# A change to a kernel

A Trainium2 kernel in Tile. Each change is traced through the code before it is run; then its result is given, and at the end why.

## The inputs

From the reference program:

~~~python
kernel_name = 'mk_adj_resnorm_d2_adj_256_4917a7'
_drawn_inputs = setup_inputs
def setup_inputs(seed: int = 0):
    np.random.seed(seed)
    _w = jnp.asarray
    def _rec_inputs():
        import jax
        import jax.numpy as jnp
        _gk = jax.random.key(seed)
        x = -0.0002928 + 1 * jax.random.normal(jax.random.fold_in(_gk, 1), (8, 2048, 256), jnp.float32)
        _a = jax.random.bernoulli(jax.random.fold_in(_gk, 2), 0.00390625, (2048, 2048))
        _a = jnp.logical_or(_a, jnp.swapaxes(_a, -1, -2))
        _a = jnp.logical_or(_a, jnp.eye(2048, dtype=bool))
        adj = _a.astype(jnp.int32)
        return x, adj
    x, adj = _rec_inputs()
    def _L0_gnn_setup():
        import jax, jax.numpy as jnp
        import numpy as np
        ALPHA = 0.2
        NEG_INF = -1000000000000.0
        key = jax.random.key(seed)
        k1, k2, k3, k4, k5 = jax.random.split(key, 5)
        B, N, C_in, C_out = (8, 2048, 256, 256)
        inp = jax.random.normal(k1, (B, N, C_in), dtype=jnp.float32)
        adj = jax.random.randint(k2, (N, N), 0, 2, dtype=jnp.int32)
        limit = 1.414 * np.sqrt(6.0 / (C_in + C_out))
        W1 = jax.random.uniform(k3, (C_in, C_out), jnp.float32, -limit, limit)
        W2 = jax.random.uniform(k4, (C_in, C_out), jnp.float32, -limit, limit)
        W3 = jax.random.uniform(k5, (C_in, C_out), jnp.float32, -limit, limit)
        return {'inp': inp, 'adj': adj, 'W1': W1, 'W2': W2, 'W3': W3}
    _L0_gnn_all = _L0_gnn_setup()
    _L0_gnn_in = {k: v for k, v in _L0_gnn_all.items() if k in ('W1', 'W2', 'W3', )}
    del _L0_gnn_all
    def _L1_gnn_setup():
        import jax, jax.numpy as jnp
        import numpy as np
        IN_DIM = 256
        OUT_DIM = 64
        NUM_HEADS = 4
        ALPHA = 0.2
        NEG_INF = -9000000000000000.0
        key = jax.random.key(seed)
        k1, k2, k3, k4 = jax.random.split(key, 4)
        B, N = (4, 2048)
        h = jax.random.normal(k1, (B, N, IN_DIM), dtype=jnp.float32)
        adj = jax.random.randint(k2, (N, N), 0, 2, dtype=jnp.int32)
        W = jax.random.normal(k3, (IN_DIM, NUM_HEADS * OUT_DIM), dtype=jnp.float32) * (1.0 / np.sqrt(IN_DIM))
        a = jax.random.normal(k4, (2 * OUT_DIM,), dtype=jnp.float32) * (1.0 / np.sqrt(2 * OUT_DIM))
        return {'h': h, 'adj': adj, 'W': W, 'a': a}
    _L1_gnn_all = _L1_gnn_setup()
    _L1_gnn_in = {k: v for k, v in _L1_gnn_all.items() if k in ('W', 'a', )}
    del _L1_gnn_all
    return {
        "x": x,
        "adj": adj,
        "L0_gnn_W1": _L0_gnn_in["W1"],
        "L0_gnn_W2": _L0_gnn_in["W2"],
        "L0_gnn_W3": _L0_gnn_in["W3"],
        "L1_gnn_W": _L1_gnn_in["W"],
        "L1_gnn_a": _L1_gnn_in["a"],
    }
def setup_inputs(seed=0):
    import zlib
    import numpy as np
    out = dict(_drawn_inputs(seed))
    spreads = {}
    factors = {}
    for name, (base, spread) in spreads.items():
        noise = np.random.default_rng([zlib.crc32(name.encode()), seed]).standard_normal(out[name].shape)
        drawn = base * np.exp(spread * noise) if base else spread * noise
        out[name] = jnp.asarray(drawn.astype(out[name].dtype))
    for name, factor in factors.items():
        out[name] = (out[name] * factor).astype(out[name].dtype)
    return out
~~~

## The kernel

This version passes the check below. Parts that the changes do not touch are left out, as marked.

~~~python
import math
from collections import deque
from contextlib import ExitStack
from functools import partial
from heapq import heappop, heappush
import concourse.bass as bass
import concourse.tile as tile
from concourse import mybir
from concourse.bass import ts
from concourse.masks import make_identity
from concourse._compat import with_exitstack
F32 = mybir.dt.float32
BF16 = mybir.dt.bfloat16
I32 = mybir.dt.int32
I16 = mybir.dt.int16
I8 = mybir.dt.int8
AF = mybir.ActivationFunctionType
ALU = mybir.AluOpType
AX = mybir.AxisListType
PSUM = bass.MemoryType.PSUM
AT = bass.IndirectOffsetOnAxis
P = 128
ALPHA = 0.2
EPS = 1e-5
H = 4
D = 64
MASKED = -127.0
DOWN = 2.0**-60
UP = 2.0**60
LOWEST = -3.0e38
SLOTS = (36, 24, 22, 21, 20, 19, 19, 18, 17, 17, 16, 15, 15, 14, 13, 12)
CHUNK = 2
RING = 16
SPLIT = 16
LEAD = 5
LATE = 6
SLACK = 9
AHEAD = 2
BLOCKS = 24
SHARE = 5
FAR = float(2**16)
class Weights:
    def __init__(self, nc, const, tmp, ps_tile, w1, w2, w3, wq, a, C, tag):
        KC = C // P
        self.ident = const.tile([P, P], F32, tag="ident", name=f"{tag}ident")
        make_identity(nc, self.ident)
        self.mhalf = const.tile([P, 1], F32, tag="mhalf", name=f"{tag}mhalf")
        nc.gpsimd.memset(self.mhalf, -0.5)
        self.roots = const.tile([P, 2], F32, tag="roots", name=f"{tag}roots")
        nc.gpsimd.memset(self.roots[:, 0:1], EPS)
        nc.gpsimd.memset(self.roots[:, 1:2], -math.log(2.0) / 3.0)
        self.w3 = const.tile([P, KC, C], F32, tag="w3", name=f"{tag}w3_sb")
        self.sqs = const.tile([P, KC, C + 3 * H], F32, tag="wqs", name=f"{tag}wqs")
        self.wqs = self.sqs[:, :, H:]
        self.A = const.tile([P, KC, C], F32, tag="A", name=f"{tag}A")
        a_bc = const.tile([P, 2 * D], F32, tag="a_bc", name=f"{tag}a_bc")
        w12 = tmp.tile([P, 2, KC, C], F32, tag="t", name=f"{tag}w12")
        for t, src in ((w12[:, 0], w1), (w12[:, 1], w2), (self.w3, w3)):
            nc.scalar.dma_start(t, src.rearrange("(k p) d -> p k d", p=P))
        nc.scalar.dma_start(self.wqs[:, :, :C], wq.rearrange("(k p) d -> p k d", p=P))
        nc.scalar.dma_start(a_bc, a.rearrange("(o d) -> o d", o=1).to_broadcast([P, 2 * D]))
        self.given = w12, a_bc
        self.of = nc, tmp, ps_tile, C, tag
    def products(self):
        nc, tmp, ps_tile, C, tag = self.of
        w12, a_bc = self.given
        KC = C // P
        wT = tmp.tile([P, 2, KC, C], F32, tag="t", name=f"{tag}wT")
        for i in range(2):
            pt = ps_tile(f"{tag}ps_w{i}")
            ptv = pt[:, : KC * C].rearrange("p (k d) -> p k d", k=KC)
            for kd in range(KC):
                for kc in range(KC):
# ... lines 74 to 88 left out
        for k in range(KC):
            for j in range(2):
                prod = tmp.tile([P, H, D], F32, tag="t", name=f"{tag}wa_{k}_{j}")
# ... lines 92 to 101 left out
    def rows_of(self, nc, const, j, C):
        self.wd = const.tile([P, C // P, P], F32, tag="wd", name="wd")
        nc.gpsimd.memset(self.wd, 0.0)
        for k in range(C // P):
            nc.vector.tensor_copy(
                self.wd[:, k, :].rearrange("p (h r) -> p h r", h=H)[:, :, 0],
                self.wqs[:, k, C + (1 - j) * H : C + (2 - j) * H],
            )
@with_exitstack
def fast_path(
    ctx: ExitStack,
    tc: tile.TileContext,
    x: bass.AP,
    adj: bass.AP,
    w1: bass.AP,
    w2: bass.AP,
    w3: bass.AP,
    wq: bass.AP,
    a: bass.AP,
    out: bass.AP,
    flag: bass.AP,
):
    nc = tc.nc
    B, N, C = x.shape
    NT = N // P
    KC = C // P
    HB = B // 2
    HC = HB * C
    MOST = 2 + max(SPLIT - 1, SLOTS[0] // 2)
    HG = HB * H
    HW = HC // 2
    CD = C + H
    QW = 2 * CD
    offs = [sum(SLOTS[:t]) for t in range(NT)]
    total = sum(SLOTS)
    const = ctx.enter_context(tc.tile_pool(name="const", bufs=1))
    ring = ctx.enter_context(tc.tile_pool(name="ring", bufs=RING))
    xop = ctx.enter_context(tc.tile_pool(name="xown", bufs=2))
    xrp = ctx.enter_context(tc.tile_pool(name="xres", bufs=3))
    gp = ctx.enter_context(tc.tile_pool(name="g", bufs=2))
    wp = ctx.enter_context(tc.tile_pool(name="wide", bufs=4))
    qp = ctx.enter_context(tc.tile_pool(name="q", bufs=1))
    hsp = ctx.enter_context(tc.tile_pool(name="hs", bufs=1))
    ep = ctx.enter_context(tc.tile_pool(name="e", bufs=3))
    dp = ctx.enter_context(tc.tile_pool(name="diag", bufs=4))
    sp = ctx.enter_context(tc.tile_pool(name="small", bufs=4))
    ps = ctx.enter_context(tc.tile_pool(name="ps", bufs=4, space=PSUM))
    psa = ctx.enter_context(tc.tile_pool(name="psa", bufs=4, space=PSUM))
    def ps_tile(name):
        return ps.tile([P, 512], F32, tag="ps", name=name)
    def acc_tile(name):
        return psa.tile([P, 512], F32, tag="acc", name=name)
    def ring_tile(name):
        return ring.tile([P, CHUNK * 2 * QW], F32, tag="ring", name=name)
    def wide_tile(name):
        return wp.tile([P, 2 * QW], F32, tag="t", name=name)
    def gather(dst, table, index):
        nc.gpsimd.indirect_dma_start(
            out=dst, out_offset=None, in_=table, in_offset=AT(ap=index, axis=0),
            bounds_check=table.shape[0] - 1, oob_is_err=False,
        )
    def scatter(group, table, index, src):
        nc.gpsimd.engine_nop()
        ins = nc.gpsimd.indirect_dma_start(
            out=table, out_offset=AT(ap=index, axis=0), in_=src, in_offset=None
        )
        tc.declare_no_dep(ins.ins, group=group, reason="no row is written twice")
        tc.add_to_no_dep_group(group, ins.ins)
    xg = [tc.dram_tile([N, HC], F32, name=f"xg_{h}") for h in range(2)]
    edges = tc.dram_tile([N, N], I16, name="edges")
    x1s = [tc.dram_tile([N, HC], F32, name=f"x1s_{h}") for h in range(2)]
    qg = [tc.dram_tile([N, 2 * QW], F32, name=f"qg_{h}") for h in range(2)]
    own_d = [tc.dram_tile([N, HG], F32, name=f"own_{h}") for h in range(2)]
# ... lines 175 to 179 left out
    ident = w.ident
    twice = const.tile([P, 64], F32, tag="twice", name="twice")
# ... lines 182 to 187 left out
    count = xrp.tile([P, N], I16, tag="xr", name="count")
    nc.gpsimd.iota(count, pattern=[[1, N]], base=1, channel_multiplier=0)
    ids = const.tile([P, NT], F32, tag="ids", name="ids")
# ... lines 191 to 193 left out
    meta = gp.tile([P, NT, 8], F32, tag="g", name="meta")
    nc.gpsimd.memset(meta, 0.0)
    ones = const.tile([P, P], F32, tag="ones", name="ones")
    nc.gpsimd.memset(ones, 1.0)
    deg = const.tile([P, NT], F32, tag="deg", name="deg")
    junk = hsp.tile([P, N], BF16, tag="hs", name="junk")
    def numbered(r):
        v = r.bitcast(I16)[:, :N]
        nc.vector.scalar_tensor_tensor(v, r[:, :N].bitcast(I32), 0.0, count, ALU.is_gt, ALU.mult)
        return v
# ... lines 204 to 211 left out
    key = const.tile([P, NT], F32, tag="key", name="key")
    nc.vector.scalar_tensor_tensor(key, deg, float(N), ids, ALU.mult, ALU.subtract)
    nkey = const.tile([P, NT], F32, tag="nkey", name="nkey")
# ... lines 215 to 227 left out
    rank = const.tile([P, NT], F32, tag="rank", name="rank")
    ranki = const.tile([P, NT], I32, tag="ranki", name="ranki")
    sign = const.tile([P, NT // 2], F32, tag="sign", name="sign")
# ... lines 231 to 253 left out
    ranked = const.tile([P, 2, NT], F32, tag="ranked", name="ranked")
    for i in range(2):
        pm = ps_tile(f"ps_meta_{i}")[:, :NT]
        nc.tensor.transpose(
            pm, metas.rearrange("t (p n) -> t n p", n=8)[:, i, :], ident[:NT, :NT]
        )
        nc.vector.tensor_copy(ranked[:, i, :], pm)
    order = const.tile([P, NT], I32, tag="order", name="order")
    nc.vector.tensor_copy(order, ranked[:, 0, :])
    degs = ranked[:, 1, :]
    orderR = const.tile([P, NT, 2], I32, tag="orderR", name="orderR")
    orderP = const.tile([P, NT, 2], I32, tag="orderP", name="orderP")
    half = const.tile([P, NT, 2], F32, tag="half", name="half")
    oidx = const.tile([P, 2, 2, NT, 2], I32, tag="oidx", name="oidx")
    idx = const.tile([P, total], I32, tag="idx", name="idx")
    neg = const.tile([P, total], F32, tag="neg", name="neg")
    nc.vector.tensor_scalar(
        half.rearrange("p t r -> p (t r)"),
        ids[:, 0:1].to_broadcast([P, 2 * NT]), 63.5, None, ALU.is_gt,
    )
    for r in range(2):
        rr = slice(64 * r, 64 * r + 64)
        pr = ps_tile(f"ps_half_{r}")[:, :NT]
        for c in range(2):
            nc.tensor.matmul(
                pr[64 * c : 64 * c + 64],
                lhsT=ident[rr, rr],
                rhs=ranked[rr, 0, :],
                start=True,
                stop=True,
                tile_position=(64 * r, 64 * c),
            )
        nc.vector.tensor_copy(orderR[:, :, r], pr)
    nc.vector.scalar_tensor_tensor(orderP, orderR, 2.0, half, ALU.mult, ALU.add)
    setup.__exit__(None, None, None)
    ctx.enter_context(tc.manual_schedule(engines={mybir.EngineType.Pool}))
    def checks():
        worst = wide_tile("worst")[:, :P]
        nc.gpsimd.memset(worst, 0.0)
        bad = const.tile([P, NT + 3], F32, tag="bad", name="bad")
        found, known = bad[:, NT + 1 : NT + 2], bad[:, NT + 2 : NT + 3]
        nc.vector.tensor_scalar(bad[:, :NT], degs, 0.5, None, ALU.is_lt)
        listless = wide_tile("listless")[:, :total]
        nc.vector.tensor_scalar(listless, neg, 0.0, 0.0, ALU.is_lt, ALU.add, accum_out=found)
        nc.vector.tensor_reduce(known, degs, AX.X, ALU.add)
        nc.vector.tensor_tensor(known, known, found, ALU.add)
        nc.vector.tensor_scalar(bad[:, NT : NT + 1], known, float(total), None, ALU.not_equal)
        nc.vector.tensor_reduce(worst[:, 0:1], bad[:, : NT + 1], AX.X, ALU.max)
        yield
        pb = ps_tile("ps_bad")
        nc.tensor.transpose(pb[:, :P], worst, ident)
        yield
        most = const.tile([P, 1], F32, tag="most", name="most")
        nc.vector.tensor_reduce(most[0:1, :], pb[0:1, :P], AX.X, ALU.max)
        nc.vector.tensor_copy(flag, most[0:1, :])
        yield
        nc.vector.scalar_tensor_tensor(half, half, 2.0 * N, orderR, ALU.mult, ALU.add)
        for h in range(2):
            for j in range(2):
                nc.vector.tensor_scalar(
                    oidx[:, h, j], half, float((h * HB + j) * N), None, ALU.add
                )
    up = list(range(NT))[::-1]
    def statistics(y, name):
        st = sp.tile([P, 2, nc.vector.BN_STATS_DIM], F32, tag="st", name=f"st_{name}")
        for i in range(2):
            nc.vector.bn_stats(st[:, i, :], y[:, 2 * i : 2 * i + 2, :].rearrange("p b c -> p c b"))
            yield
        mv = st.rearrange("p i (b s) -> p (i b) s", s=3)
        return mv[:, :, 1], mv[:, :, 2]
    def root(mv, name):
        _, var = mv
        z = sp.tile([P, HB], F32, tag="z", name=f"z_{name}", bufs=2)
        nc.scalar.activation(z, var, AF.Ln, bias=w.roots[:, 0:1], scale=1.0 / C)
        nc.scalar.activation(z, z, AF.Exp, bias=w.roots[:, 1:2], scale=-0.5)
        return z
    def factors(mv, z, name):
        mean, var = mv
        rstd = sp.tile([P, HB], F32, tag="rstd", name=f"rstd_{name}")
        nc.vector.scalar_tensor_tensor(rstd, z, 1.0 / C, z, ALU.mult, ALU.mult)
        nc.vector.scalar_tensor_tensor(rstd, var, EPS * C, rstd, ALU.add, ALU.mult)
        nc.vector.scalar_tensor_tensor(
            rstd, rstd, 3.0 * 2.0 ** (-2.0 / 3.0), z, ALU.subtract, ALU.mult, reverse0=True
        )
        nmr = sp.tile([P, HB], F32, tag="nmr", name=f"nmr_{name}")
        nc.vector.scalar_tensor_tensor(nmr, mean, -1.0, rstd, ALU.mult, ALU.mult)
        return rstd, nmr
    def normalise(dst, y, b, rstd, nmr):
        nc.scalar.activation(
            dst[:, b, :], y[:, b, :], AF.Identity,
            bias=nmr[:, b : b + 1], scale=rstd[:, b : b + 1],
        )
    def due(distance, stage, *args):
        heappush(events, (clock[0] + distance, len(stamps), partial(stage, *args)))
        stamps.append(None)
    def turn(src, name, i, dst):
        pt = ps_tile(f"ps_t_{name}_{i}")
        for j in range(4):
            nc.tensor.transpose(pt[:, ts(j, P)], src[:, ts(4 * i + j, P)], ident)
        due(2, nc.scalar.copy, dst[:, ts(i, 512)], pt)
    def project(srcT, weight, name, i, distance, evict):
        pp = ps_tile(f"ps_p_{name}_{i}")
        for j in range(2):
            for k in range(KC):
                nc.tensor.matmul(
                    pp[:, ts(j, C)],
                    lhsT=srcT[:, ts((2 * i + j) * KC + k, P)],
                    rhs=weight[:, k, :],
                    start=(k == 0),
                    stop=(k == KC - 1),
                )
        due(distance, evict, i, pp)
    class Unit:
        def __init__(self, layer, h, t):
            self.layer, self.h, self.t = layer, h, t
            self.K = SLOTS[t]
            self.name = f"{layer}_{h}_{t}"
            n = self.K
            if layer == 0 and n >= SPLIT:
                n = CHUNK * ((n + 2) // (2 * CHUNK))
            elif n > RING * CHUNK * 3 // 4:
                n = -(-n // 2)
            self.parts = [(0, n), (n, self.K - n)][: 1 if n == self.K else 2]
            self.chunks = [[] for _ in self.parts]
            self.p = [None] * len(self.parts)
            self.ps = [None] * len(self.parts)
            self.m, self.s, self.diags = [], [], []
            self.xo = None
            self.ready = False
    scored, tabled = [0], [0]
    late = deque()
    events, stamps = [], []
    clock = [0]
    credits = [RING]
    jobs = deque()
    def chunk_job(u, i, c):
        k0, K = u.parts[i]
        n = min(CHUNK, K - c * CHUNK)
        r = ring_tile(f"s_{u.name}_{i}_{c}")
        table = (xg, qg)[u.layer][u.h]
        rows = r[:, : CHUNK * table.shape[1]].rearrange("p (s w) -> p s w", s=CHUNK)
        for s in range(n):
            o = offs[u.t] + k0 + c * CHUNK + s
            gather(rows[:, s, :], table[:, :], idx[:, o : o + 1])
        u.chunks[i].append((rows, n, clock[0]))
    def pump():
        while jobs and credits[0] > 0 and jobs[0][0]():
            credits[0] -= 1
            jobs.popleft()[1]()
    listed = [False] * NT
    loaded = {}
    def list_job(t):
        r = ring_tile(f"nb_{t}")
        if t in up[:3]:
            gather(r[:, :N].bitcast(I32), adj, order[:, t : t + 1])
        else:
            gather(r.bitcast(I16)[:, :N], edges[:, :], order[:, t : t + 1])
        loaded[t] = r
    def neighbours(t):
        K, o = SLOTS[t], offs[t]
        while t not in loaded:
            yield
        at = clock[0] + 4
        while clock[0] < at:
            yield
        v = loaded[t].bitcast(I16)[:, :N]
# ... lines 420 to 422 left out
        some = sp.tile([P, 8 * BLOCKS], F32, tag="some", name=f"some_{t}", bufs=1)
# ... lines 424 to 429 left out
        m = sp.tile([P, 40], F32, tag="m", name=f"m_{t}", bufs=2)
# ... lines 431 to 436 left out
        far = sp.tile([P, 40], F32, tag="far", name=f"far_{t}", bufs=2)[:, :K]
# ... lines 438 to 440 left out
        )
        listed[t] = True
    def own_rows(u):
        u.xo = xop.tile([P, HC], F32, tag="xo", name=f"xo_{u.name}")
        gather(u.xo, xg[u.h][:, :], order[:, u.t : u.t + 1])
    def before0(u):
        if u.xo is None:
            own_rows(u)
        xo = u.xo
        u.xr = xrp.tile([P, 2, HW], F32, tag="xr", name=f"xr_{u.name}")
        for r in range(2):
            for c in range(2):
                nc.sync.dma_start(
                    u.xr[64 * c : 64 * c + 64, r, :], xo[64 * r : 64 * r + 64, ts(c, HW)]
                )
        for _ in range(4):
            yield
        xT = wide_tile(f"xT_{u.name}")
        for i in range(2):
            turn(xo, f"x_{u.name}", i, xT)
            yield
        for _ in range(3):
            yield
        while scored[0] < u.index - 1:
            yield
        u.g = gp.tile([P, HC], F32, tag="g", name=f"g_{u.name}")
        for i in range(2):
            project(
                xT, w.A, f"g_{u.name}", i, 2,
                lambda i, pp: nc.scalar.copy(u.g[:, ts(i, 512)], pp),
            )
            yield
        yield
        yield
        yield
        u.ready = True
    def logits0(u):
        while not u.ready:
            yield 0
        for i, (k0, K) in enumerate(u.parts):
            n, o = f"{u.name}_{i}", offs[u.t] + k0
            last = i == len(u.parts) - 1
            if i == 0:
                both = ep.tile([P, 2, HB, MOST], F32, tag="e", name=f"e_{n}")
            e = both[:, i, :, : 1 + K + 1]
            for k in range(K):
                c, s = divmod(k, CHUNK)
                while len(u.chunks[i]) <= c:
                    yield 0
                while clock[0] < u.chunks[i][c][2] + 3:
                    yield 0
                rows = u.chunks[i][c][0]
                for b in range(HB):
                    jt = sp.tile([P, C], BF16, tag="j", name=f"j_{n}_{k}_{b}", bufs=4)
                    nc.vector.tensor_tensor_reduce(
                        out=jt,
                        in0=rows[:, s, ts(b, C)],
                        in1=u.g[:, ts(b, C)],
                        scale=1.0,
                        scalar=0.0,
                        op0=ALU.mult,
                        op1=ALU.add,
                        accum_out=e[:, b, 1 + k : 2 + k],
                    )
                yield 1
            p = e[:, :, 1 : 1 + K]
            nc.vector.scalar_tensor_tensor(p, p, ALPHA, p, ALU.mult, ALU.max)
            nc.vector.tensor_tensor(
                p, p, neg[:, o : o + K].unsqueeze(1).to_broadcast([P, HB, K]), ALU.add
            )
            v = p
            if i:
                v = e[:, :, : 1 + K]
                nc.vector.tensor_copy(e[:, :, 0], u.m[0])
            m = sp.tile([P, HG], F32, tag="m1", name=f"m_{n}")[:, :HB]
            u.m.append(m)
            nc.vector.tensor_reduce(m, v, AX.X, ALU.max)
            nc.vector.tensor_tensor(
                v, v, m.unsqueeze(2).to_broadcast([P, HB, v.shape[2]]), ALU.subtract
            )
            due(2, nc.scalar.activation, v, v, AF.Exp)
            due(4, weights0, u, i, K, e, m)
            yield 0
    def weights0(u, i, K, e, m):
        p = v = e[:, :, 1 : 1 + K]
        sm = sp.tile([P, HG], F32, tag="s1", name=f"s_{u.name}_{i}")[:, :HB]
# ... lines 527 to 540 left out
    def spread_shares(u, e):
        fs = sp.tile([P, 2, 2], F32, tag="f0", name=f"f0_{u.name}", bufs=2)
# ... lines 543 to 556 left out
    def shares(u, G):
        f = sp.tile([P, 2, HG], F32, tag="f", name=f"f_{u.name}", bufs=1)[:, :, :G]
        top = sp.tile([P, HG], F32, tag="top", name=f"top_{u.name}", bufs=1)[:, :G]
# ... lines 560 to 568 left out
        fs = sp.tile([P, 2, 2, HG // 2], F32, tag="fs", name=f"fs_{u.name}", bufs=1)
# ... lines 570 to 603 left out
    def diagonals():
        for u in units[: 2 * NT]:
            for i, (k0, K) in enumerate(u.parts):
                while u.p[i] is None:
                    yield 0
                for k in range(K):
                    diag = dp.tile([P, HB, 64], F32, tag="dg", name=f"dg_{u.name}_{i}_{k}")
                    for b in range(HB):
                        nc.scalar.activation(
                            diag[:, b, :], twice, AF.Copy, scale=u.p[i][:, b, k : k + 1]
                        )
                    u.diags.append(diag)
                    yield 1
    def sums0(u):
        u.accs = []
        for i, (k0, K) in enumerate(u.parts):
            acc = None
            for k in range(K):
                while len(u.diags) <= k0 + k:
                    yield 0
                if acc is None:
                    acc = [acc_tile(f"acc_{u.name}_{i}_{r}") for r in range(2)]
                c, s = divmod(k, CHUNK)
# ... lines 627 to 630 left out
                if i == 1 and k == 4:
                    u.hs = hsp.tile([P, HC], F32, tag="hs", name=f"hs_{u.name}")
                    for r in range(2):
                        for j in range(2):
                            nc.scalar.activation(
                                u.hs[:, ts(2 * r + j, C)], u.accs[0][r][:, ts(j, C)], AF.Copy,
                                scale=u.fs[:, r, j : j + 1],
                            )
                yield 1
            u.accs.append(acc)
    def after0(u):
        h, t, n = u.h, u.t, u.name
        def whole():
            if len(u.parts) == 2:
                for r in range(2):
                    v = u.hs[:, ts(r, HW)]
                    nc.vector.tensor_tensor(v, v, u.accs[1][r], ALU.add)
            else:
                u.hs = hsp.tile([P, HC], F32, tag="hs", name=f"hs_{u.name}")
                for r in range(2):
                    nc.scalar.copy(u.hs[:, ts(r, HW)], u.accs[0][r])
        def turn_h(i):
            if i == 0:
                u.hT = wide_tile(f"hT_{n}")
            turn(u.hs, f"h_{n}", i, u.hT)
        def project_h(i):
            if i == 0:
                u.y = wide_tile(f"y0_{n}")[:, :HC]
                u.yb = u.y.rearrange("p (b c) -> p b c", b=HB)
                u.st = sp.tile([P, 2, nc.vector.BN_STATS_DIM], F32, tag="st", name=f"st_{n}")
            project(u.hT, w.w3, f"h_{n}", i, 3, residual)
        def residual(i, pp):
            nc.vector.scalar_tensor_tensor(
                u.y[:, ts(i, 512)], pp, 0.0, u.xr[:, i, :], ALU.max, ALU.add
            )
            nc.vector.bn_stats(
                u.st[:, i, :], u.yb[:, 2 * i : 2 * i + 2, :].rearrange("p b c -> p c b")
            )
            if i == 1:
                mv = u.st.rearrange("p i (b s) -> p (i b) s", s=3)
                u.mv = mv[:, :, 1], mv[:, :, 2]
                due(2, roots)
        def roots():
            u.z = root(u.mv, n)
            due(2, scales)
        def scales():
            u.scales = factors(u.mv, u.z, n)
            due(2, norms, 0)
            due(3, norms, 2)
        def norms(b0):
            for b in (b0, b0 + 1):
                normalise(u.yb, u.yb, b, *u.scales)
            if b0:
                nc.sync.dma_start(x1s[h][ts(t, P), :], u.y)
                due(2, turn_x, 0)
                due(3, turn_x, 1)
        def turn_x(i):
            if i == 0:
                u.x1T = wide_tile(f"x1T_{n}")
            turn(u.y, f"x1_{n}", i, u.x1T)
            due(4, queries, i)
        def queries(r):
            if r == 0:
                u.qrow = qp.tile([P, 2, QW + 2 * H], F32, tag="q", name=f"q_{n}")
            for j in range(2):
                i = 2 * r + j
                pq = ps_tile(f"ps_q_{n}_{i}")
                for k in range(KC):
                    nc.tensor.matmul(
                        pq[:, : C + 2 * H],
                        lhsT=u.x1T[:, ts(i * KC + k, P)],
                        rhs=w.sqs[:, k, j * H : j * H + CD + H],
                        start=(k == 0),
                        stop=(k == KC - 1),
                    )
                due(
                    2, nc.scalar.copy, u.qrow[:, r, ts(j, CD + H)], pq[:, : CD + H]
                )
            if r == 1:
                due(3, own_terms)
        def own_terms():
            for c in range(2):
                for j in range(2):
                    nc.sync.dma_start(
                        own_d[h][ts(t, P), ts(2 * c + j, H)].rearrange("(r p) g -> p r g", r=2),
                        u.qrow[64 * c : 64 * c + 64, :, j * (QW + H) : j * (QW + H) + H],
                    )
            late.append((clock[0] + 4, store))
        def store():
            for r in range(2):
                scatter(
                    f"q{h}",
                    qg[h].rearrange("n (q c) -> (n q) c", q=2),
                    orderP[:, t, r : r + 1],
                    u.qrow[:, r, H : H + QW],
                )
            tabled[0] += 1
        split = len(u.parts) == 2
        at = 4 if split else 2
        due(at, whole)
        for i in range(2):
            due(at + 2 + i, turn_h, i)
            due(at + 7 + i, project_h, i)
    def before1(u):
        h, t = u.h, u.t
        u.own = sp.tile([P, HG], F32, tag="own", name=f"own_{u.name}")
        nc.sync.dma_start(u.own, own_d[h][ts(t, P), :])
        u.ready = True
        yield
    def logits1(u):
        while not u.ready:
            yield 0
        for i, (k0, K) in enumerate(u.parts):
            n, o = f"{u.name}_{i}", offs[u.t] + k0
            wide = [P, K, HG]
            so = u.own.rearrange("p (b g) -> p b g", b=HB)
            e = ep.tile(wide, F32, tag="e", name=f"e_{n}")
            for c in range(-(-K // CHUNK)):
                while len(u.chunks[i]) <= c:
                    yield 0
                while clock[0] < u.chunks[i][c][2] + 5:
                    yield 0
                rows, ns, _ = u.chunks[i][c]
                nc.vector.tensor_tensor(
                    e[:, c * CHUNK : c * CHUNK + ns, :].rearrange("p s (b g) -> p s b g", b=HB),
                    rows[:, :ns, :].rearrange("p s (b w) -> p s b w", b=HB)[:, :, :, C:],
                    so.unsqueeze(1).to_broadcast([P, ns, HB, H]),
                    ALU.add,
                )
# ... lines 760 to 766 left out
            m = sp.tile([P, HG], F32, tag="m1", name=f"m1_{n}")
# ... lines 768 to 773 left out
            sm = sp.tile([P, HG], F32, tag="s1", name=f"s1_{n}")
# ... lines 775 to 788 left out
    def sums1(u):
        u.xr = xrp.tile([P, 2, HW], F32, tag="xr", name=f"xr_{u.name}")
# ... lines 791 to 826 left out
    def after1(u):
# ... lines 828 to 858 left out
        yb = y.rearrange("p (b c) -> p b c", b=HB)
        mv = yield from statistics(yb, n)
        def store(o):
            for r in range(2):
                for j in range(2):
                    scatter(
                        "out",
                        out.rearrange("b n c -> (b n) c"),
                        oidx[:, h, j, t, r : r + 1],
                        o[:, 2 * r + j, :],
                    )
        rstd, nmr = factors(mv, root(mv, n), n)
        o = wide_tile(f"o_{n}")[:, :HC].rearrange("p (b c) -> p b c", b=HB)
        yield
        for b in range(HB):
            normalise(o, yb, b, rstd, nmr)
            if b % 2 == 1:
                yield
        late.append((clock[0] + LATE, lambda: store(o)))
    units = [Unit(0, h, t) for h in range(2) for t in up]
    mixed = up[:8] + up[15:] + up[8:15]
    units += [Unit(1, 0, t) for t in mixed] + [Unit(1, 1, t) for t in mixed[::-1]]
    for j, u in enumerate(units):
        if j == 0:
            for t in up[:3]:
                jobs.append((lambda: True, lambda t=t: list_job(t)))
        elif j + 2 < NT:
            t = up[j + 2]
            jobs.append((lambda: True, lambda t=t: list_job(t)))
        for i, (k0, K) in enumerate(u.parts):
            for c in range(-(-K // CHUNK)):
                jobs.append(
                    (
                        lambda u=u: listed[u.t] and (u.layer == 0 or tabled[0] >= NT * (u.h + 1)),
                        lambda u=u, i=i, c=c: chunk_job(u, i, c),
                    )
                )
    for j, u in enumerate(units):
        u.index = j
    before = (before0, before1)
    logits = (logits0, logits1)
    sums = (sums0, sums1)
    ahead = [0.0]
    def all_logits():
        for u in units:
            yield from logits[u.layer](u)
            scored[0] += 1
    stream = all_logits()
    drawing, drawn = diagonals(), [0]
    queues = [deque() for _ in range(3)]
    starts, ends, lists = queues
    def tick(limit):
        pump()
        while late and late[0][0] <= clock[0]:
            late.popleft()[1]()
        while events and events[0][0] <= clock[0]:
            heappop(events)[2]()
        if drawn[0] < AHEAD:
            drawn[0] += next(drawing, 0)
        for _ in range(2):
            if ahead[0] < limit:
                ahead[0] += next(stream, 0)
        for queue in queues:
            for _ in range(min(len(queue), 2)):
                if queue and next(queue[0], queue) is queue:
                    queue.popleft()
        clock[0] += 1
    ordered = tc.manual_schedule(
        engines={mybir.EngineType.DVE, mybir.EngineType.Activation, mybir.EngineType.PE}
    )
    ordered.__enter__()
    for t in up[:3]:
        lists.append(neighbours(t))
    for u in units[:3]:
        starts.append(before[u.layer](u))
    for j, u in enumerate(units):
        begun = False
        if 0 < j and j + 2 < NT:
            lists.append(neighbours(up[j + 2]))
        if j == NT:
            ends.append(checks())
        if j == 2 * NT:
            ordered.__exit__(None, None, None)
        ends_of = [u.K - k0 - K for k0, K in u.parts]
        follow = [K for _, K in u.parts[1:]] + [units[min(j + 1, len(units) - 1)].parts[0][1]]
        while len(ends) > 1:
            tick(0)
        if 2 <= j < 10:
            b, i = divmod(j - 2, 2)
            n = ts(i, N // 2)
            nc.gpsimd.dma_start(xg[1][n, ts(b, C)], x[HB + b, n])
        if j + 3 < 2 * NT:
            own_rows(units[j + 3])
        left = float(u.K)
        for share in sums[u.layer](u):
            ahead[0] -= share
            drawn[0] -= share if u.layer == 0 else 0
            left -= share
            i = next(i for i, end in enumerate(ends_of) if left > end or end == 0)
            tick(follow[i] + (SLACK if u.layer == 0 else left - ends_of[i] + LEAD))
            if not begun and left <= u.K / 2 and j + 3 < len(units):
                begun = True
                v = units[j + 3]
                starts.append(before[v.layer](v))
        if u.layer == 0:
            after0(u)
        else:
            ends.append(after1(u))
    while any(queues) or late or events:
        tick(0)
@with_exitstack
def general_path(
    ctx: ExitStack,
    tc: tile.TileContext,
    x: bass.AP,
    adj: bass.AP,
    w1: bass.AP,
    w2: bass.AP,
    w3: bass.AP,
    wq: bass.AP,
    a: bass.AP,
    out: bass.AP,
):
    nc = tc.nc
    B, N, C = x.shape
    NT = N // P
    KC = C // P
    NCH = N // 512
    const = ctx.enter_context(tc.tile_pool(name="gconst", bufs=1))
    maskp = ctx.enter_context(tc.tile_pool(name="gmask", bufs=1))
    xp = ctx.enter_context(tc.tile_pool(name="gxrow", bufs=NT))
    widep = ctx.enter_context(tc.tile_pool(name="gwide", bufs=2 * H))
    valp = ctx.enter_context(tc.tile_pool(name="gval", bufs=1))
    tp = ctx.enter_context(tc.tile_pool(name="gt", bufs=4))
    ptp = ctx.enter_context(tc.tile_pool(name="gpT", bufs=2))
    ep = ctx.enter_context(tc.tile_pool(name="gepi", bufs=2))
    sp = ctx.enter_context(tc.tile_pool(name="gsmall", bufs=8))
    ps = ctx.enter_context(tc.tile_pool(name="gps", bufs=3, space=PSUM))
    psa = ctx.enter_context(tc.tile_pool(name="gpsa", bufs=2, space=PSUM))
    def ps_tile(name):
        return ps.tile([P, 1024], F32, tag="ps", name=name)
    def wide_tile(name):
        return widep.tile([P, N], F32, tag="wide", name=name)
# ... lines 1002 to 1004 left out
    ident = w.ident
    mask = maskp.tile([P, NT, N], I8, tag="mask", name="gmask")
    for it in range(NT):
        t = tp.tile([P, N], I32, tag="t", name=f"gadj_{it}")
        nc.scalar.dma_start(t, adj[ts(it, P), :])
        nc.vector.tensor_scalar(mask[:, it, :], t, 0.0, MASKED, ALU.is_le, ALU.mult)
    def batch(b):
        xrows = []
        for it in range(NT):
            t = xp.tile([P, C], F32, tag="x", name=f"gx_{it}")
            nc.sync.dma_start(t, x[b, ts(it, P), :])
            xrows.append(t)
        def transpose_rows(dst, name):
            for g in range(NT // 4):
                pt = ps_tile(f"gps_x_{name}_{g}").rearrange("p (k n) -> p k n", k=KC)
                for j in range(4):
                    for k in range(KC):
                        nc.tensor.transpose(
                            pt[:, k, ts(j, P)], xrows[4 * g + j][:, ts(k, P)], ident
                        )
                nc.vector.tensor_copy(dst[0][:, ts(g, 512)], pt[:, 0, :])
                nc.scalar.copy(dst[1][:, ts(g, 512)], pt[:, 1, :])
        def transpose_p(t, name):
            pT = ptp.tile([P, NT, P], F32, tag="pT", name=f"gpT_{name}")
            for half in range(2):
                pt = ps_tile(f"gps_t_{name}_{half}").rearrange("p (j n) -> p j n", n=P)
                for j in range(8):
                    nc.tensor.transpose(pt[:, j, :], t[:, ts(half * 8 + j, P)], ident)
                nc.scalar.copy(pT[:, ts(half, 8), :], pt)
            return pT
        def masked_max(t, it, name):
            mx = sp.tile([P, 1], F32, tag="mx", name=f"gmx_{name}")
# ... lines 1037 to 1046 left out
            nm = sp.tile([P, 1], F32, tag="nm", name=f"gnm_{name}")
            nc.vector.tensor_scalar_mul(nm, mx, -1.0)
            return nm
        def layernorm(y, dst, name):
            st = sp.tile([P, nc.vector.BN_STATS_DIM], F32, tag="st", name=f"gst_{name}")
            nc.vector.bn_stats(st, y)
            mv = sp.tile([P, nc.vector.BN_AGGR_DIM], F32, tag="mv", name=f"gmv_{name}")
            nc.vector.bn_aggr(mv, st)
            rstd = sp.tile([P, 1], F32, tag="rstd", name=f"grstd_{name}")
            nc.gpsimd.tensor_scalar_add(rstd, mv[:, 1:2], EPS)
            nc.gpsimd.tensor_tensor(rstd, rstd, w.mhalf, ALU.pow)
            nc.vector.tensor_scalar(dst, y, mv[:, 0:1], rstd, ALU.subtract, ALU.mult)
        xT = [wide_tile(f"gxT_{k}") for k in range(KC)]
# ... lines 1060 to 1074 left out
        h3 = valp.tile([P, NT, C], F32, tag="val", name="gh3")
# ... lines 1076 to 1087 left out
        for it in range(NT):
            t = tp.tile([P, N], F32, tag="t", name=f"gt0_{it}")
# ... lines 1090 to 1103 left out
            sm = sp.tile([P, 1], F32, tag="sm0", name=f"gsm0_{it}")
            nc.scalar.activation(t, t, AF.Exp, bias=nm, accum_out=sm)
            pT = transpose_p(t, f"0_{it}")
            acc = psa.tile([P, 512], F32, tag="acc", name=f"gacc0_{it}")[:, :C]
# ... lines 1108 to 1111 left out
            rs = sp.tile([P, 1], F32, tag="rs0", name=f"grs0_{it}")
            nc.vector.reciprocal(rs, sm)
            u = ep.tile([P, C], F32, tag="u", name=f"gu0_{it}")
            nc.scalar.activation(u, acc, AF.Relu, scale=rs)
            y = ep.tile([P, C], F32, tag="y", name=f"gy0_{it}")
            nc.vector.tensor_tensor(y, u, xrows[it], ALU.add)
            layernorm(y, xrows[it], f"0_{it}")
        xT = [wide_tile(f"gx1T_{k}") for k in range(KC)]
        transpose_rows(xT, "1")
        dT = tp.tile([P, N], F32, tag="t", name="gdT")
# ... lines 1122 to 1133 left out
        q = valp.tile([P, NT, C], F32, tag="val", name="gq")
        s = sp.tile([P, NT, H], F32, tag="s", name="gs", bufs=1)
# ... lines 1136 to 1156 left out
        for it in range(NT):
            sm = sp.tile([P, H], F32, tag="sm1", name=f"gsm1_{it}")
            acc = psa.tile([P, 512], F32, tag="acc", name=f"gacc1_{it}")[:, :C]
            for h in range(H):
                t = tp.tile([P, N], F32, tag="t", name=f"gt1_{it}_{h}")
# ... lines 1162 to 1175 left out
            rs = sp.tile([P, H], F32, tag="rs1", name=f"grs1_{it}")
            nc.vector.reciprocal(rs, sm)
            u = ep.tile([P, C], F32, tag="u", name=f"gu1_{it}")
# ... lines 1179 to 1184 left out
            n = ep.tile([P, C], F32, tag="n", name=f"gn_{it}")
            nc.vector.tensor_scalar_min(n, u, 0.0)
            nc.scalar.activation(n, n, AF.Exp)
            y = ep.tile([P, C], F32, tag="y", name=f"gy1_{it}")
# ... lines 1189 to 1206 left out
):
    nc = tc.nc
    flagp = ctx.enter_context(tc.tile_pool(name="flag", bufs=1))
    flag = flagp.tile([1, 1], I32, tag="flag", name="flag")
# ... lines 1211 to 1216 left out
_INS = ["x", "adj", "L0_gnn_W1", "L0_gnn_W2", "L0_gnn_W3", "L1_gnn_W", "L1_gnn_a"]
def kernel(**inputs):
# ... lines 1219 to 1225 left out
    for name in _INS:
        v = _np.ascontiguousarray(inputs[name])
        arrays[f"in_{name}_dram"] = v
        args.append(
            nc.dram_tensor(
# ... lines 1231 to 1234 left out
    args.append(nc.dram_tensor("out_0_dram", shape, F32, kind="ExternalOutput").ap())
# ... lines 1236 to 1240 left out
~~~

## The check

Each version is built for the chip and then run in the instruction-level simulator with its race detector on. The run must end, and the outputs must be finite and agree with the reference within bounds. A version can fail by a data race, a semaphore race, a deadlock, NaN or inf, wrong values, a read of memory that it has not written, or a refusal by the build. The simulator fills memory that was never written with NaN and refuses most reads of bytes that still belong to an earlier tile. Tile gives a tile its slot at its first write; tiles of one tag take their slots in the order in which the code first writes them, while other ready work may be reordered; a deadlock over slots is found when the kernel is built. The race detector takes semaphore waits and drains, with what follows from them, as order. Queue order serves between TensorE's matmuls and transposes, except in the row-tile case below; on another engine it does not order a compute instruction's write after an earlier compute instruction's read, whatever the distance. It also counts as data races, when nothing orders them, two engines on one PSUM bank and 32-partition quadrant, reads included; two matmuls from different row tiles of one tiling mode into one bank and quadrant; and two Pool instructions in which different Q7 cores both read or both write the same 16 partitions, the cores being counted from each operand's start partition. A wait on an engine's compute instruction covers its earlier compute instructions. Most reads of SBUF or PSUM bytes last written under another tensor's name are refused, padding included.

## Change 1, to the kernel above

~~~diff
--- before.py
+++ after.py
@@ -31,7 +31,7 @@
 SLOTS = (36, 24, 22, 21, 20, 19, 19, 18, 17, 17, 16, 15, 15, 14, 13, 12)
 CHUNK = 2
 RING = 16
-SPLIT = 16
+SPLIT = 19
 LEAD = 5
 LATE = 6
 SLACK = 9
@@ -136,8 +136,8 @@
     total = sum(SLOTS)
     const = ctx.enter_context(tc.tile_pool(name="const", bufs=1))
     ring = ctx.enter_context(tc.tile_pool(name="ring", bufs=RING))
-    xop = ctx.enter_context(tc.tile_pool(name="xown", bufs=2))
-    xrp = ctx.enter_context(tc.tile_pool(name="xres", bufs=3))
+    xop = ctx.enter_context(tc.tile_pool(name="xown", bufs=1))
+    xrp = ctx.enter_context(tc.tile_pool(name="xres", bufs=4))
     gp = ctx.enter_context(tc.tile_pool(name="g", bufs=2))
     wp = ctx.enter_context(tc.tile_pool(name="wide", bufs=4))
     qp = ctx.enter_context(tc.tile_pool(name="q", bufs=1))
@@ -289,7 +289,7 @@
     ctx.enter_context(tc.manual_schedule(engines={mybir.EngineType.Pool}))
     def checks():
         worst = wide_tile("worst")[:, :P]
-        nc.gpsimd.memset(worst, 0.0)
+        nc.vector.memset(worst, 0.0)
         bad = const.tile([P, NT + 3], F32, tag="bad", name="bad")
         found, known = bad[:, NT + 1 : NT + 2], bad[:, NT + 2 : NT + 3]
         nc.vector.tensor_scalar(bad[:, :NT], degs, 0.5, None, ALU.is_lt)
@@ -346,23 +346,25 @@
     def due(distance, stage, *args):
         heappush(events, (clock[0] + distance, len(stamps), partial(stage, *args)))
         stamps.append(None)
-    def turn(src, name, i, dst):
-        pt = ps_tile(f"ps_t_{name}_{i}")
-        for j in range(4):
-            nc.tensor.transpose(pt[:, ts(j, P)], src[:, ts(4 * i + j, P)], ident)
-        due(2, nc.scalar.copy, dst[:, ts(i, 512)], pt)
-    def project(srcT, weight, name, i, distance, evict):
-        pp = ps_tile(f"ps_p_{name}_{i}")
-        for j in range(2):
-            for k in range(KC):
-                nc.tensor.matmul(
-                    pp[:, ts(j, C)],
-                    lhsT=srcT[:, ts((2 * i + j) * KC + k, P)],
-                    rhs=weight[:, k, :],
-                    start=(k == 0),
-                    stop=(k == KC - 1),
-                )
-        due(distance, evict, i, pp)
+    def turn(src, name, dst):
+        for i in range(2):
+            pt = ps_tile(f"ps_t_{name}_{i}")
+            for j in range(4):
+                nc.tensor.transpose(pt[:, ts(j, P)], src[:, ts(4 * i + j, P)], ident)
+            due(2, nc.scalar.copy, dst[:, ts(i, 512)], pt)
+    def project(srcT, weight, name, distance, evict):
+        for i in range(2):
+            pp = ps_tile(f"ps_p_{name}_{i}")
+            for j in range(2):
+                for k in range(KC):
+                    nc.tensor.matmul(
+                        pp[:, ts(j, C)],
+                        lhsT=srcT[:, ts((2 * i + j) * KC + k, P)],
+                        rhs=weight[:, k, :],
+                        start=(k == 0),
+                        stop=(k == KC - 1),
+                    )
+            due(distance + i, evict, i, pp)
     class Unit:
         def __init__(self, layer, h, t):
             self.layer, self.h, self.t = layer, h, t
@@ -379,7 +381,7 @@
             self.ps = [None] * len(self.parts)
             self.m, self.s, self.diags = [], [], []
             self.xo = None
-            self.ready = False
+            self.ready = self.turned = False
     scored, tabled = [0], [0]
     late = deque()
     events, stamps = [], []
@@ -444,8 +446,8 @@
         u.xo = xop.tile([P, HC], F32, tag="xo", name=f"xo_{u.name}")
         gather(u.xo, xg[u.h][:, :], order[:, u.t : u.t + 1])
     def before0(u):
-        if u.xo is None:
-            own_rows(u)
+        while u.xo is None:
+            yield
         xo = u.xo
         u.xr = xrp.tile([P, 2, HW], F32, tag="xr", name=f"xr_{u.name}")
         for r in range(2):
@@ -456,23 +458,18 @@
         for _ in range(4):
             yield
         xT = wide_tile(f"xT_{u.name}")
-        for i in range(2):
-            turn(xo, f"x_{u.name}", i, xT)
-            yield
-        for _ in range(3):
+        turn(xo, f"x_{u.name}", xT)
+        u.turned = True
+        for _ in range(4):
             yield
         while scored[0] < u.index - 1:
             yield
         u.g = gp.tile([P, HC], F32, tag="g", name=f"g_{u.name}")
-        for i in range(2):
-            project(
-                xT, w.A, f"g_{u.name}", i, 2,
-                lambda i, pp: nc.scalar.copy(u.g[:, ts(i, 512)], pp),
-            )
+        project(
+            xT, w.A, f"g_{u.name}", 2, lambda i, pp: nc.scalar.copy(u.g[:, ts(i, 512)], pp)
+        )
+        for _ in range(5):
             yield
-        yield
-        yield
-        yield
         u.ready = True
     def logits0(u):
         while not u.ready:
@@ -649,16 +646,14 @@
                 u.hs = hsp.tile([P, HC], F32, tag="hs", name=f"hs_{u.name}")
                 for r in range(2):
                     nc.scalar.copy(u.hs[:, ts(r, HW)], u.accs[0][r])
-        def turn_h(i):
-            if i == 0:
-                u.hT = wide_tile(f"hT_{n}")
-            turn(u.hs, f"h_{n}", i, u.hT)
-        def project_h(i):
-            if i == 0:
-                u.y = wide_tile(f"y0_{n}")[:, :HC]
-                u.yb = u.y.rearrange("p (b c) -> p b c", b=HB)
-                u.st = sp.tile([P, 2, nc.vector.BN_STATS_DIM], F32, tag="st", name=f"st_{n}")
-            project(u.hT, w.w3, f"h_{n}", i, 3, residual)
+        def turn_h():
+            u.hT = wide_tile(f"hT_{n}")
+            turn(u.hs, f"h_{n}", u.hT)
+        def project_h():
+            u.y = wide_tile(f"y0_{n}")[:, :HC]
+            u.yb = u.y.rearrange("p (b c) -> p b c", b=HB)
+            u.st = sp.tile([P, 2, nc.vector.BN_STATS_DIM], F32, tag="st", name=f"st_{n}")
+            project(u.hT, w.w3, f"h_{n}", 3, residual)
         def residual(i, pp):
             nc.vector.scalar_tensor_tensor(
                 u.y[:, ts(i, 512)], pp, 0.0, u.xr[:, i, :], ALU.max, ALU.add
@@ -682,13 +677,12 @@
                 normalise(u.yb, u.yb, b, *u.scales)
             if b0:
                 nc.sync.dma_start(x1s[h][ts(t, P), :], u.y)
-                due(2, turn_x, 0)
-                due(3, turn_x, 1)
-        def turn_x(i):
-            if i == 0:
-                u.x1T = wide_tile(f"x1T_{n}")
-            turn(u.y, f"x1_{n}", i, u.x1T)
-            due(4, queries, i)
+                due(2, turn_x)
+        def turn_x():
+            u.x1T = wide_tile(f"x1T_{n}")
+            turn(u.y, f"x1_{n}", u.x1T)
+            due(4, queries, 0)
+            due(6, queries, 1)
         def queries(r):
             if r == 0:
                 u.qrow = qp.tile([P, 2, QW + 2 * H], F32, tag="q", name=f"q_{n}")
@@ -715,7 +709,7 @@
                         own_d[h][ts(t, P), ts(2 * c + j, H)].rearrange("(r p) g -> p r g", r=2),
                         u.qrow[64 * c : 64 * c + 64, :, j * (QW + H) : j * (QW + H) + H],
                     )
-            late.append((clock[0] + 4, store))
+            late.append((clock[0] + 1, store))
         def store():
             for r in range(2):
                 scatter(
@@ -728,9 +722,8 @@
         split = len(u.parts) == 2
         at = 4 if split else 2
         due(at, whole)
-        for i in range(2):
-            due(at + 2 + i, turn_h, i)
-            due(at + 7 + i, project_h, i)
+        due(at + 2, turn_h)
+        due(at + 6, project_h)
     def before1(u):
         h, t = u.h, u.t
         u.own = sp.tile([P, HG], F32, tag="own", name=f"own_{u.name}")
@@ -898,7 +891,7 @@
     before = (before0, before1)
     logits = (logits0, logits1)
     sums = (sums0, sums1)
-    ahead = [0.0]
+    ahead, opened, owned = [0.0], [0], [0]
     def all_logits():
         for u in units:
             yield from logits[u.layer](u)
@@ -908,6 +901,10 @@
     queues = [deque() for _ in range(3)]
     starts, ends, lists = queues
     def tick(limit):
+        m = owned[0]
+        if m < min(opened[0] + 4, 2 * NT) and (m == 0 or units[m - 1].turned):
+            own_rows(units[m])
+            owned[0] += 1
         pump()
         while late and late[0][0] <= clock[0]:
             late.popleft()[1]()
@@ -947,8 +944,7 @@
             b, i = divmod(j - 2, 2)
             n = ts(i, N // 2)
             nc.gpsimd.dma_start(xg[1][n, ts(b, C)], x[HB + b, n])
-        if j + 3 < 2 * NT:
-            own_rows(units[j + 3])
+        opened[0] = j
         left = float(u.K)
         for share in sums[u.layer](u):
             ahead[0] -= share
~~~

### Trace

1. The diff, in order.
   - `SPLIT` 16→19: parts of layer-0 units, and `MOST`.
   - `xop` bufs 2→1 and `xrp` 3→4: tags `xo` and `xr`.
   - `worst` memset moves from Pool to DVE.
   - `turn` and `project` each write two `ps` tiles per call; `project` evicts at `distance + i`.
   - `before0`: waits for `u.xo`, sets `turned`, new yield counts, copies to `g`.
   - `turn_h`, `project_h`, `turn_x`, `queries`: new distances.
   - `store` at +1 instead of +4.
   - `own_rows` moves into `tick`, gated by `owned`, `opened` and `turned`.

2. Space and shapes. `xo` is [128,1024] F32, 4096 bytes per partition; `xr` is 2·512·4 = 4096, and `count` is 2048·2 = 4096. One slot goes and one comes, net 0. `MOST` is 2+max(18,18) = 20, formerly 2+max(15,18) = 20. The widest unsplit layer-0 unit is now K=18, needing 1+18+1 = 20 columns. It fits exactly.

3. Splits. K=19 gives 2·(21//4) = 10 and 9; K=36 gives 18 and 18. Every second part has at least 9 slots, so the `i == 1 and k == 4` scaling still happens. An unsplit 18 takes 9 chunks of the 16 credits, so a whole part can be gathered. The credit return is in left-out lines of `sums0`.

4. `worst` on DVE: a memset of SBUF F32 is legal there. It writes all 128 columns before `worst[:, 0:1]` is overwritten and before the transpose reads them. No unwritten column reaches PE.

5. Does `project` for `g` read a complete `xT`? Let `turn` be emitted in tick T; its copies are events of T+2. With two steps a tick, the four yields bring the projection to T+2 at the earliest, whether `turn` was the first or second step. In `tick`, events run before `queues`, so both copies are emitted first. With one generator in `starts` it is later still. Closed.

6. Does `logits0` read `g` before its second half is written? Projection in tick T gives copies at T+2 and T+3. Five yields at two steps per tick set `ready` at T+2 at the earliest, in the queue stage, after that tick's stream. The stream first sees it at T+3, after the T+3 events. The margin is zero ticks but the order is right, so the copy precedes the read in code and Tile sees a true dependency.

7. The chain after `sums0`, with A = c0+4 (split) or c0+2: `whole` A, `turn_h` A+2 (copies A+4), `project_h` A+6, residuals A+9 and A+10, roots A+12, scales A+14, norms A+16 and A+17, `turn_x` A+19 (copies A+21), queries A+23 and A+25, last `qrow` copies A+27, `own_terms` A+28, `store` A+29. Each producer precedes its reader. `qrow` has one slot; the next unit's first copy is at A'+25, and the smallest A'−A is 10 (unit 15 split, unit 16 with K=12 unsplit), so A+35 is after A+29. The scatter's Pool wait looks back to copies already emitted.

8. Can four `ps` slots deadlock? At A+25, `queries(1)` has an older stamp than the copies of `queries(0)`, so four tiles are live, and a neighbour's projection may add one or two. PE then waits for a release emitted later. Releases come with the `queries(0)` copies of the same tick, and ACT has nothing before them that needs the blocked matmuls. For a turn or projection arriving with four live tiles, the oldest evictions are due within 2 or 3 ticks with older stamps than its own copies, so ACT never meets the new tile's copy before the releasing one. A diagonal on ACT needs at the latest the sum two slots back, thus at the earliest three ticks after a blocked PE, in the part of `tick` after the events. The `queries(0)` plus `project_h` plus `g` case also drains: `g` takes the slots of `queries(0)`, `queries(1)` follows. No cycle.

9. `wide`, four slots: `xT` up to its projection, `hT` A+4..A+6, `y` A+9..A+19, `x1T` A+21..A+25. With the next A' = A+13, `y'` starts at A+22: at most `xT`, `x1T`, `y'`. With A' = A+10, `y'` starts at A+19 beside `y` and `xT`. `worst` and `listless` come in the first tick of unit 16, when unit 14's tiles are finished. Closed.

10. One `xo` slot. `own_rows(m)` needs `units[m - 1].turned`, so the four `xr` DMAs and eight transposes reading the old tile are already in the code. Python progress: unit m's `before0` is appended during unit m−3, when `opened + 4` = m+1 > m, and `starts` steps only its head, so `xo` always arrives. The last index is 31.

11. A forward wait remains possible. The Pool gather for unit m+1 waits for the `xr` DMAs of unit m, which wait for the `xr` slot of unit m−4, freed by its second residual. Tightest case: unit 15 ends at c0. Its residuals are at c0+13 and c0+14. `before0(19)` starts after six ticks, so `xr(19)` is emitted near c0+6 and waits. `own_rows(20)` needs `opened` = 17, first at c0+12. Pool stands there until the c0+14 residual.
   Does DVE need a blocked gather before that residual? Chunks emitted at c0+12 or later are read when `clock` reaches chunk+3, c0+15. The logits of c0+12 and c0+13 read chunks no later than c0+10, ahead of the block. The residual's matmuls were emitted at c0+10. It runs and Pool is freed.

12. Other units. Unsplit: second residual at c0+12, next K at least 13, so the own gather is emitted after it. Split: residual at c0+14, next K at least 20 except the case above. For `xr(3)` the slot is that of `count`, whose use in `numbered` is printed; whether `neighbours` calls it is left out. Those for the first three lists come before their logits.

13. Data order: `xo`, `xr` and `worst` accesses carry Tile's dependencies, and `own_rows(16)` comes at `opened` = 13, after the `xg[1]` loads of j = 2..9. No manual exemption was added.

14. Weighing. No fault is certain on the printed lines. The riskiest new access is the gather into the single `xo` slot at unit 20; the line `while clock[0] < u.chunks[i][c][2] + 3` keeps DVE from needing what it blocks. Next is the second half of `g`, closed at zero margin by events running before the stream. The forecast is a pass, with residual doubt over slot deadlocks in left-out lines.

Verdict before the run: it passes the check (chance of passing: 85 in 100).

### Result

The version passed the check. It also gave the right result on a Trainium2 chip.

## Why change 1 passed

A near version deadlocked:

~~~text
DeadlockException: Deadlock detected!
Tile xo_0_0_14_567 (needed by I-570, InstDMACopy from kernel.py::159) is waiting for a slot of tag 'xo' of pool 'xown' (bufs=1); all of that tag's slots are held by xo_0_0_12_455.
If the tiles on a line above must be live at the same time, raise bufs= for their tag or give some of them another tag.
  line 1228, in kernel: with _tile.TileContext(nc) as tc:
~~~

From that version to this one:

~~~diff
--- before.py
+++ after.py
@@ -382,5 +382,5 @@
             self.m, self.s, self.diags = [], [], []
             self.xo = None
-            self.ready = False
+            self.ready = self.turned = False
     scored, tabled = [0], [0]
     late = deque()
@@ -447,6 +447,6 @@
         gather(u.xo, xg[u.h][:, :], order[:, u.t : u.t + 1])
     def before0(u):
-        if u.xo is None:
-            own_rows(u)
+        while u.xo is None:
+            yield
         xo = u.xo
         u.xr = xrp.tile([P, 2, HW], F32, tag="xr", name=f"xr_{u.name}")
@@ -460,4 +460,5 @@
         xT = wide_tile(f"xT_{u.name}")
         turn(xo, f"x_{u.name}", xT)
+        u.turned = True
         for _ in range(4):
             yield
@@ -891,5 +892,5 @@
     logits = (logits0, logits1)
     sums = (sums0, sums1)
-    ahead = [0.0]
+    ahead, opened, owned = [0.0], [0], [0]
     def all_logits():
         for u in units:
@@ -901,4 +902,8 @@
     starts, ends, lists = queues
     def tick(limit):
+        m = owned[0]
+        if m < min(opened[0] + 4, 2 * NT) and (m == 0 or units[m - 1].turned):
+            own_rows(units[m])
+            owned[0] += 1
         pump()
         while late and late[0][0] <= clock[0]:
@@ -940,6 +945,5 @@
             n = ts(i, N // 2)
             nc.gpsimd.dma_start(xg[1][n, ts(b, C)], x[HB + b, n])
-        if j + 3 < 2 * NT:
-            due(2, own_rows, units[j + 3])
+        opened[0] = j
         left = float(u.K)
         for share in sums[u.layer](u):
~~~

The easiest place to break is the single `xo` slot. The near version had two ways to claim it. The first three units called `own_rows` inside `before0`, while `due(2, own_rows, units[j + 3])` also claimed it from `events`. The generators in `starts` advance only at the head, so the gather for unit 3 (t=12) could be written before that of unit 1 (t=14).

The message shows exactly this: `xo_0_0_14_567` waits while `xo_0_0_12_455` holds the one slot. Likely the cycle closes on PE, whose order is manual: unit 3's transposes, which release its tile, are written behind unit 1's, which need the missing tile. The message names the tiles, not that PE pair.

The passing version has one issuer. `tick` takes `m = owned[0]`, so gathers go in unit order, and `units[m - 1].turned` holds the next one back until the four `xr` DMAs and eight transposes of the previous tile are in the code. `before0` only waits, with `while u.xo is None`. The deciding rule is from the checker's text: tiles of one tag are first written in code order, and a slot cycle is found at build.

The trace in hindsight. Step 10 decided it: it names the `turned` gate and the readers already written. It did not name out-of-order claims by the first units, and step 14 ranked the gather at unit 20 above that risk.

One step holds false words. Step 8's "the sum two slots back" is only a bound; counted from the latest sum it is three back: `dp` has `bufs=4`, the diagonal for k+1 is drawn after sum k, and it needs the tile that sum k−3 read. Step 12: "next K at least 20 except the case above"; after t=6 (19) comes t=5, also 19. The residual at c0+14 still precedes c0+19, so the conclusion stands.

Step 8's claim that the mixed `ps` case drains was partly guessed, and steps 3 and 12 left lines unseen. The build and simulator pass settle the slot-deadlock doubts for this code; the chip run gave the right result.

To carry over. When a tag drops to one slot under manual engine order, list every place that first writes it, including deferred events and start-up calls. Check that the claims follow the order of the consumers and that each previous tile's readers are already written.
